# A change to a kernel

A Trainium2 kernel in raw Bass. Each change is traced through the code before it is run; then its result is given, and at the end why.

## The inputs

From the reference program:

~~~python
kernel_name = 'mk_prb_d1_jaxref_r8_7519e2'
~~~

The reference program's inputs, by name, type and shape:

~~~text
L0_attn_x: float32 [4, 1024, 128]
L0_attn_rby: float32 [3]
L0_attn_Wq: float32 [128, 128]
L0_attn_bq: float32 [128]
L0_attn_Wk: float32 [128, 128]
L0_attn_bk: float32 [128]
L0_attn_Wv: float32 [128, 128]
L0_attn_bv: float32 [128]
L0_attn_Wo: float32 [128, 128]
L0_attn_bo: float32 [128]
L0_attn_ln_gamma: float32 [128]
L0_attn_ln_beta: float32 [128]
L0_ffn_gate_w: float32 [128, 8]
L0_ffn_gate_b: float32 [8]
L0_ffn_w1: float32 [8, 128, 512]
L0_ffn_b1: float32 [8, 512]
L0_ffn_w2: float32 [8, 512, 128]
L0_ffn_b2: float32 [8, 128]
~~~

## The kernel

This version passes the check below. Parts that the changes do not touch are left out, as marked.

~~~python
from contextlib import ExitStack
import concourse.bass as bass
from concourse import mybir
F32 = mybir.dt.float32
BF16 = mybir.dt.bfloat16
F32R = mybir.dt.float32r
ALU = mybir.AluOpType
ACT = mybir.ActivationFunctionType
AX_X = mybir.AxisListType.X
P = 128
B, S, D = 4, 1024, 128
H, DK = 16, 8
NT = S // P
E, F = 8, 512
FT = F // P
CH = 512
NC = S // CH
U = 4
NG = H // U
NU = B * NG
NW = NU * NC
PARTS = 3
PROD = PARTS * PARTS * DK
KR = 96
KR2 = KR + PARTS
RING = 4
HALF = 2 * S
ITEMS = 16
LEAD = 3
PI = 3.14159265358979
PI_DOWN = 3.1415925
TILES = E * FT
CHUNKS = B * NC
LAG = 2
PARTS_STORES = PARTS * NG * 16
TAIL_STEPS = 16
ORDER = "01P23TII"
TENSION = abs(1.0 - 1.0)
PHASE = 0.1
EPS_ADAPTIVE = 0.1 * 1.2246467991473532e-16
ROUND = 1.5 * 2.0 ** 23
TWO_PI_HI = 6.28125
TWO_PI_LO = 6.283185307179586 - 6.28125
class Chain:
    def __init__(self, eng, sem):
        self.eng, self.sem, self.n, self.base, self.outer = eng, sem, 0, 0, []
    def done(self, ins):
        ins.then_inc(self.sem, 1)
        self.n += 1
    def settle(self):
        self.eng.wait_ge(self.sem, self.base + self.n)
    def link(self, ins):
        self.done(ins)
        self.settle()
    def turn(self, i, per_turn):
        self.outer.append((self.base, self.n, per_turn))
        self.base = self.base + i * per_turn
    def end_turns(self, turns):
        self.base, start, per_turn = self.outer.pop()
        assert self.n - start == per_turn, (self.n - start, per_turn)
        self.n = start + turns * per_turn
def row(vec, n=P):
    return vec.partition_broadcast(n)
def build(nc, x, rby, wqT, bq, wkT, bk, wvT, bv, woT, bo, gamma, beta, gate_w, gate_b, w1, b1T, w2, b2T,
          ident_in, freq, pos, rank_in, out):
    with ExitStack() as whole:
        def sb(ctx, name, shape, dt=F32):
            return ctx.enter_context(nc.sbuf_tensor(name, shape, dt))
        def sem(name):
            return whole.enter_context(nc.semaphore(name))
        qk_parts = nc.dram_tensor("qk_parts", (2, NU, PARTS, DK, U, S), BF16, kind="Internal").ap()
        mask_rows = nc.dram_tensor("mask_rows", (B, E, S), BF16, kind="Internal").ap()
        xp_rows = nc.dram_tensor("xp_rows", (B, S, D), F32, kind="Internal").ap()
        attn_sums = nc.dram_tensor("attn_sums", (2, B, P, S), F32, kind="Internal").ap()
        bank = whole.enter_context(nc.psum_tensor("bank", [P, 8, CH], F32))
        X = sb(whole, "X", [P, B * NT, D])
        V = sb(whole, "V", [P, B * NT, D])
# ... lines 78 to 149 left out
        max_ready = sem("max_ready")
        max_turned = sem("max_turned")
        maxT_ready = sem("maxT_ready")
        maxT_parts = sem("maxT_parts")
# ... lines 154 to 157 left out
        av_done = sem("av_done")
        sums_out = sem("sums_out")
        sums_stored = sem("sums_stored")
# ... lines 161 to 175 left out
        def two_banks(i):
            return bank[:, i:i + 2, :].rearrange("p c s -> p (c s)")
        with ExitStack() as experts:
# ... lines 179 to 184 left out
            XTH = sb(experts, "XTH", [P, B * S], F32R)
            XTL = sb(experts, "XTL", [P, B * S], F32R)
            with ExitStack() as one:
# ... lines 188 to 215 left out
                def tiles(t, b):
                    return t[:, bass.ds(b * NT, NT), :]
                def spread(t):
                    return t.unsqueeze(2).to_broadcast([P, NT, E])
                ranks = order[:].unsqueeze(1).to_broadcast([P, NT, E])
                with nc.Block() as block:
                    @block.sync
                    def _(sp):
                        xv = x.rearrange("b (t p) d -> p (b t) d", p=P)
                        for b in range(B):
                            sp.dma_start(X[:, b * NT:(b + 1) * NT, :], xv[:, b * NT:(b + 1) * NT, :]).then_inc(x_in[b], 16)
                        for dst, src in ((ident[:], ident_in), (gw[:], gate_w), (wq[:], wqT), (wk[:], wkT), (wv[:], wvT)):
                            sp.dma_start(dst, src).then_inc(weights_in, 16)
                        for dst, src in ((B1[:], b1T), (B2[:], b2T), (wo[:], woT)):
                            sp.dma_start(dst, src).then_inc(late_in, 16)
                        def move(b, first=False):
                            if not first:
                                sp.wait_ge(low_ready, 2 * b)
                            pair = bass.ds(b * (E // B), E // B)
                            sp.dma_start(raw[:, 0], w1[pair].rearrange("e d f -> d e f")).then_inc(experts_in, 16)
                            for i in range(E // B):
                                sp.dma_start(raw[:, 1, i, :].rearrange("p (t d) -> p t d", d=D),
                                             w2[bass.ds(b * (E // B) + i, 1)].rearrange(
                                                 "o (t p) d -> p (o t) d", p=P)).then_inc(experts_in, 16)
                            sp.wait_ge(xp_ready, b + 1)
                            sp.dma_start(xp_rows[bass.ds(b, 1)].rearrange("o (t p) d -> p (o t) d", p=P),
                                         xs[:]).then_inc(xp_stored, 16)
                            sp.wait_ge(maskT_ready, b + 1)
                            sp.dma_start(mask_rows[bass.ds(b, 1)].rearrange("o e s -> (o e) s"),
                                         maskT[:]).then_inc(mask_stored, 16)
                            for m, ready, stored in ((0, q_parts, q_stored), (1, k_parts, k_stored)):
                                sp.wait_ge(ready, b + 1)
                                for n in range(PARTS):
                                    for g in range(NG):
                                        rows = slice(g * U * DK, (g + 1) * U * DK)
                                        sp.dma_start(qk_parts[m, bass.ds(b * NG + g, 1), n].rearrange(
                                            "o d u s -> u (o d) s"), parts[rows, m, n, :]).then_inc(stored, 16)
                        move(0, first=True)
                        with sp.Fori(1, B) as b:
                            move(b)
                        sp.wait_ge(late_in, 3 * 16)
                        sp.wait_ge(xp_stored, B * 16)
                        sp.wait_ge(mask_stored, B * 16)
                        sp.wait_ge(q_stored, B * PARTS_STORES)
                        sp.wait_ge(k_stored, B * PARTS_STORES)
                    @block.scalar
                    def _(act):
# ... lines 263 to 273 left out
                        nc.scalar.activation(std, var, ACT.Sqrt).then_inc(std_ready, 1)
                        def front(b, first=False):
                            if not first:
                                act.wait_ge(gate_ready, b)
                                act.wait_ge(xn_split, b)
                            act.wait_ge(xn_turned, b + 1)
                            nc.scalar.copy(xnT[:], two_banks(0)).then_inc(xnT_ready, 1)
                            nc.scalar.copy(XTH[:, bass.ds(b * S, S)], two_banks(0)).then_inc(xnT_ready, 1)
                            act.wait_ge(xp_turned, b + 1)
                            nc.scalar.copy(xpT[:], two_banks(2)).then_inc(xpT_ready, 1)
                            act.wait_ge(prob_in, b + 1)
                            nc.scalar.activation(gate[:, 2], gate[:, 1], ACT.Exp).then_inc(prob_exp, 1)
# ... lines 286 to 301 left out
                            act.wait_ge(q_rest, b + 1)
                            nc.scalar.copy(parts[:, 0, 1, :], q32[:]).then_inc(q_second, 1)
                            act.wait_ge(k_rest, b + 1)
                            nc.scalar.copy(parts[:, 1, 1, :], k32[:]).then_inc(k_second, 1)
                            if not first:
                                act.wait_ge(mask_stored, b * 16)
                            act.wait_ge(mask_turned, b + 1)
                            nc.scalar.copy(maskT[:], bank[0:E, 6:8, :].rearrange("p c s -> p (c s)")).then_inc(maskT_ready, 1)
                            if not first:
                                act.wait_ge(low_ready, 2 * b)
                            act.wait_ge(experts_in, b * (3 * 16) + 3 * 16)
                            pair = bass.ds(b * (E // B), E // B)
                            nc.scalar.copy(W1H[:, pair, :], raw[:, 0]).then_inc(high_ready, 1)
                            nc.scalar.copy(W2H[:, pair, :], raw[:, 1]).then_inc(high_ready, 1)
                        front(0, first=True)
                        with act.Fori(1, B) as b:
                            front(b)
                    @block.vector
                    def _(dve):
# ... lines 321 to 368 left out
                        ch.link(v.reciprocal(rstd, rstd))
                        def normalise(b, first=False):
                            if not first:
                                dve.wait_ge(xn_turned, b)
# ... lines 373 to 379 left out
                        GATE_STEPS = 16
                        def front(b, ahead=True):
                            dve.wait_ge(xnT_ready, 2 * b + 2)
                            v.tensor_tensor(XTL[:, bass.ds(b * S, S)], xnT[:], XTH[:, bass.ds(b * S, S)].bitcast(F32),
# ... lines 384 to 421 left out
                    @block.gpsimd
                    def _(pool):
                        tt = nc.gpsimd.tensor_tensor
                        def encode(b, first=False):
                            pool.wait_ge(xn_ready, b + 1)
                            if not first:
                                pool.wait_ge(xp_turned, b)
                                pool.wait_ge(xp_stored, b * 16)
                            tt(xs[:], xc[:], pe_[:], ALU.add).then_inc(xp_ready, 1)
                        def front(b, ahead=True):
                            pool.wait_ge(k_read, 2 * b + 2)
                            tt(k32[:], k32[:], parts[:, 1, 0, :], ALU.subtract).then_inc(k_rest, 1)
                            if ahead:
                                encode(b + 1)
                            pool.wait_ge(k_second, b + 1)
                            tt(parts[:, 1, 2, :], k32[:], parts[:, 1, 1, :], ALU.subtract).then_inc(k_parts, 1)
                            pool.wait_ge(high_ready, 2 * b + 2)
                            pair = bass.ds(b * (E // B), E // B)
                            tt(W1L[:, pair, :], raw[:, 0], W1H[:, pair, :].bitcast(F32),
                               ALU.subtract).then_inc(low_ready, 1)
                            tt(W2L[:, pair, :], raw[:, 1], W2H[:, pair, :].bitcast(F32),
                               ALU.subtract).then_inc(low_ready, 1)
                        pool.wait_ge(pe_ready, 1)
                        encode(0, first=True)
                        with pool.Fori(0, B - 1) as b:
                            front(b)
                        front(B - 1, ahead=False)
                    @block.tensor
                    def _(pe):
                        mm, turned = nc.tensor.matmul, nc.tensor.transpose
                        pe.wait_ge(weights_in, 5 * 16)
                        def front(b, first=False):
                            if not first:
                                pe.wait_ge(k_read, 2 * b)
                            pe.wait_ge(xn_ready, b + 1)
                            for t in range(NT):
                                last = turned(bank[:, t // 4, (t % 4) * P:(t % 4 + 1) * P], xc[:, t, :], ident[:])
                            last.then_inc(xn_turned, 1)
                            if not first:
                                pe.wait_ge(v_read, b)
                            pe.wait_ge(xp_ready, b + 1)
                            for t in range(NT):
                                last = turned(bank[:, 2 + t // 4, (t % 4) * P:(t % 4 + 1) * P], xs[:, t, :], ident[:])
                            last.then_inc(xp_turned, 1)
                            if not first:
                                pe.wait_ge(maskT_ready, b)
                            pe.wait_ge(xnT_ready, 2 * b + 2)
                            for t in range(NT):
                                last = mm(bank[:, 7, t * E:(t + 1) * E], xnT[:, t * P:(t + 1) * P], gw[:], start=True, stop=True)
                            last.then_inc(gate_ready, 1)
                            pe.wait_ge(xpT_ready, b + 1)
                            for c in range(NC):
                                last = mm(bank[:, 4 + c, :], wq[:], xpT[:, c * CH:(c + 1) * CH], start=True, stop=True)
                            last.then_inc(q_ready, 1)
                            for c in range(NC):
                                last = mm(bank[:, c, :], wk[:], xpT[:, c * CH:(c + 1) * CH], start=True, stop=True)
                            last.then_inc(k_ready, 1)
                            for t in range(NT):
                                last = mm(bank[:, 2 + t // 4, (t % 4) * P:(t % 4 + 1) * P], xpT[:, t * P:(t + 1) * P], wv[:],
                                          start=True, stop=True)
                            last.then_inc(v_ready, 1)
                            pe.wait_ge(mask_ready, b + 1)
                            for t in range(NT):
                                last = turned(bank[0:E, 6 + t // 4, (t % 4) * P:(t % 4 + 1) * P], mask[:, t, :], ident[:])
                            last.then_inc(mask_turned, 1)
                        front(0, first=True)
                        with pe.Fori(1, B) as b:
                            front(b)
            HIDDEN = (0, 1, 6, 7)
            CREDIT_SPLIT, CREDIT_USED, CREDIT_RELU, CREDIT_SUM, CREDIT_BASE = 2, 4, 8, 2, 1
            with ExitStack() as one:
                mask_all = sb(one, "mask_all", [P, 2, E, CH], BF16)
                hid = sb(one, "hid", [P, 2, CH])
                HH = sb(one, "HH", [P, FT, CH], F32R)
                HL = sb(one, "HL", [P, FT, CH], F32R)
                masked = sb(one, "masked", [P, 2, CH])
                acc = sb(one, "acc", [P, CH])
                with nc.Block() as block:
                    @block.sync
                    def _(sp):
                        def load_mask(c):
                            b, half = c >> 1, c & 1
                            if not isinstance(c, int):
                                b = b & (B - 1)
                                sp.compute_val(b)
                                sp.compute_val(half)
                                sp.wait_ge(mask_spread, c * 16)
                                sp.wait_ge(sum_read, (c - 1) * E + CREDIT_SUM)
                            elif c:
                                sp.wait_ge(mask_spread, c * 16)
                            sp.dma_start(mask_all[:, bass.ds(half, 1)].rearrange("p o e s -> p (o e) s"),
                                         mask_rows[bass.ds(b, 1), :, bass.ds(half * CH, CH)].rearrange(
                                             "o e s -> (o e) s").partition_broadcast(P)).then_inc(mask_spread, 16)
                        load_mask(0)
                        load_mask(1)
                        with sp.Fori(2, CHUNKS) as c:
                            load_mask(c)
                        sp.wait_ge(mask_spread, CHUNKS * 16)
                    @block.scalar
                    def _(act):
                        with act.Fori(0, CHUNKS) as c:
                            for j in range(TILES):
                                e, t, n = j // FT, j % FT, c * TILES + j
                                act.wait_ge(hid_ready, n + 1)
                                act.wait_ge(hid_split, n - 1 + CREDIT_SPLIT)
                                act.wait_ge(hid_used, n - 3 + CREDIT_USED)
                                nc.scalar.activation(hid[:, j % 2, :], bank[:, HIDDEN[t], :], ACT.Relu,
                                                     bias=B1[:, e, t:t + 1]).then_inc(hid_relu, 1)
                                nc.scalar.activation(HH[:, t, :], bank[:, HIDDEN[t], :], ACT.Relu,
                                                     bias=B1[:, e, t:t + 1]).then_inc(hid_relu, 1)
                    @block.vector
                    def _(dve):
                        v = nc.vector
                        v.memset(masked[:, 0, 0:1], 0.0).then_inc(hid_split, CREDIT_SPLIT)
                        v.memset(masked[:, 0, 1:2], 0.0).then_inc(hid_used, CREDIT_USED)
                        v.memset(masked[:, 0, 2:3], 0.0).then_inc(hid_relu, CREDIT_RELU)
                        v.memset(masked[:, 0, 3:4], 0.0).then_inc(sum_read, CREDIT_SUM)
                        v.memset(masked[:, 0, 4:5], 0.0).then_inc(base_ready, CREDIT_BASE)
                        def split(c, j):
                            n = c * TILES + j
                            dve.wait_ge(hid_relu, 2 * n + 2 + CREDIT_RELU)
                            v.tensor_tensor(HL[:, j % FT, :], hid[:, j % 2, :], HH[:, j % FT, :].bitcast(F32),
                                            ALU.subtract).then_inc(hid_split, 1)
                        def take(c, e, first=False):
                            n = c * E + e
                            dve.wait_ge(hid_used, n * FT + FT + CREDIT_USED)
                            if e == 0:
                                dve.wait_ge(mask_spread, c * 16 + 16)
                                if not first:
                                    dve.wait_ge(acc_turned, c)
                            dst = acc[:] if e == 0 else masked[:, e % 2, :]
                            v.scalar_tensor_tensor(dst, bank[:, 2 + e % 2, :], B2[:, e:e + 1],
                                                   mask_all[:, bass.ds(c & 1, 1), e, :].rearrange("p o s -> p (o s)"),
                                                   ALU.add, ALU.mult).then_inc(sum_read, 1)
                        def add(c, e):
                            dve.wait_ge(sum_read, c * E + e + 1 + CREDIT_SUM)
                            if e > 1:
                                dve.wait_ge(acc_ready, c * (E - 1) + e - 1)
                            v.tensor_tensor(acc[:], acc[:], masked[:, e % 2, :], ALU.add).then_inc(acc_ready, 1)
                        def give(c):
                            dve.wait_ge(acc_turned, c + 1)
                            xt = X[:, bass.ds(c * (NT // NC), NT // NC), :]
                            v.tensor_tensor(xt, xt, bank[:, 5, :].rearrange("p (t d) -> p t d", d=D),
                                            ALU.add).then_inc(base_ready, 1)
                        def chunk(c, first=False):
                            for j in range(TILES):
                                e = j // FT
                                split(c, j)
                                if j % FT == 2 and e:
                                    take(c, e - 1, first)
                                if j % FT == 3 and e > 1:
                                    add(c, e - 1)
                                if not first and j == 2:
                                    take(c - 1, E - 1)
                                if not first and j == 3:
                                    add(c - 1, E - 1)
                                if not first and j == 7:
                                    give(c - 1)
                        dve.wait_ge(beta_added, B)
                        chunk(0, first=True)
                        with dve.Fori(1, CHUNKS) as c:
                            chunk(c)
                        take(CHUNKS - 1, E - 1)
                        add(CHUNKS - 1, E - 1)
                        give(CHUNKS - 1)
                    @block.gpsimd
                    def _(pool):
                        for b in range(B):
                            xt = X[:, b * NT:(b + 1) * NT, :]
                            nc.gpsimd.tensor_tensor(xt, xt, beta_row[:].unsqueeze(1).to_broadcast([P, NT, D]),
                                                    ALU.add).then_inc(beta_added, 1)
                    @block.tensor
                    def _(pe):
                        mm, turned = nc.tensor.matmul, nc.tensor.transpose
                        def first_weights(c, j):
                            e, t, n = j // FT, j % FT, c * TILES + j
                            pe.wait_ge(hid_relu, 2 * (n - 3) + CREDIT_RELU)
                            dst, cols, at = bank[:, HIDDEN[t], :], slice(t * P, (t + 1) * P), bass.ds(c * CH, CH)
                            mm(dst, W1H[:, e, cols], XTH[:, at], start=True, stop=False)
                            mm(dst, W1H[:, e, cols], XTL[:, at], start=False, stop=False)
                            mm(dst, W1L[:, e, cols], XTH[:, at], start=False, stop=True).then_inc(hid_ready, 1)
                        def second_weights(c, j):
                            e, t = j // FT, j % FT
                            if t == 0:
                                pe.wait_ge(sum_read, c * E + e - 1 + CREDIT_SUM)
                            pe.wait_ge(hid_split, c * TILES + j + 1 + CREDIT_SPLIT)
                            dst, cols = bank[:, 2 + e % 2, :], slice(t * P, (t + 1) * P)
                            mm(dst, W2H[:, e, cols], HH[:, t, :], start=(t == 0), stop=False)
                            mm(dst, W2H[:, e, cols], HL[:, t, :], start=False, stop=False)
                            last = mm(dst, W2L[:, e, cols], HH[:, t, :], start=False, stop=(t == FT - 1))
                            last.then_inc(hid_used, 1)
                        def turn(c):
                            pe.wait_ge(acc_ready, c * (E - 1) + E - 1)
                            pe.wait_ge(base_ready, c + CREDIT_BASE)
                            for t in range(NT // NC):
                                last = turned(bank[:, 5, t * P:(t + 1) * P], acc[:, t * P:(t + 1) * P], ident[:])
                            last.then_inc(acc_turned, 1)
                        def chunk(c, first=False):
                            for j in range(TILES):
                                first_weights(c, j)
                                if j >= LAG:
                                    second_weights(c, j - LAG)
                                elif not first:
                                    second_weights(c - 1, TILES + j - LAG)
                                if j == 5 and not first:
                                    turn(c - 1)
                        chunk(0, first=True)
                        with pe.Fori(1, CHUNKS) as c:
                            chunk(c)
                        second_weights(CHUNKS - 1, TILES - 2)
                        second_weights(CHUNKS - 1, TILES - 1)
                        turn(CHUNKS - 1)
        STEPS = NT
        WIDE = (4, 5, 0, 1)
        CREDIT_AV, CREDIT_EXP, CREDIT_ITEM, CREDIT_PAIR = STEPS, 2, 2, 1
        CREDIT_MAX, CREDIT_SUMS = PARTS * 16, 2 * U * 16
        UC = U * S
        LOADS = 2 * PARTS
        CREDIT_UNIT = LOADS * 16
        with ExitStack() as two:
            QS = sb(two, "QS", [KR2, RING * UC], BF16)
            KS = sb(two, "KS", [KR2, RING * UC], BF16)
            probs = sb(two, "probs", [P, 2, U, CH])
            VS = sb(two, "VS", [P, STEPS, U, 32])
            row_max = sb(two, "row_max", [P, ITEMS])
            neg_max = sb(two, "neg_max", [P, ITEMS])
            maxT = sb(two, "maxT", [ITEMS, P])
            zeros = sb(two, "zeros", [ITEMS, P])
            max_rest = sb(two, "max_rest", [ITEMS, P])
            max_parts = sb(two, "max_parts", [ITEMS, PARTS, P], BF16)
            sums = sb(two, "sums", [P, 2, CH])
            blank = sb(two, "blank", [KR - PROD, S], BF16)
            one_row = sb(two, "one_row", [PARTS, S], BF16)
            with nc.Block() as block:
                @block.sync
                def _(sp):
                    def ahead(*values):
                        for value in values:
                            if not isinstance(value, int):
                                sp.compute_val(value)
                    def load_unit(u):
                        slot = u & (RING - 1)
                        ahead(slot)
                        cols = bass.ds(slot * UC, UC)
                        sp.wait_ge(unit_in, u * (LOADS * 16) + CREDIT_UNIT)
                        for i in range(PARTS):
                            rows = slice(i * PARTS * DK, (i + 1) * PARTS * DK)
                            sp.dma_start(KS[rows, cols], qk_parts[1, bass.ds(u, 1)].rearrange(
                                "o n d u s -> (o n d) (u s)")).then_inc(unit_in, 16)
                            q = qk_parts[0, bass.ds(u, 1), i].rearrange("o d u s -> (o d) (u s)")
                            sp.dma_start(QS[rows, cols], q.unsqueeze(0).to_broadcast([PARTS, DK, UC])).then_inc(unit_in, 16)
                    def load_max(v):
                        slot = v & (2 * RING - 1)
                        ahead(slot)
                        sp.wait_ge(maxT_parts, v + 2)
                        sp.wait_ge(max_in, v * (PARTS * 16) + CREDIT_MAX)
                        for n in range(PARTS):
                            sp.dma_start(QS[KR + n:KR + n + 1, bass.ds(slot * HALF, HALF)],
                                         max_parts[:, n, :]).then_inc(max_in, 16)
                    def store_sums(w):
                        b, g, c = (w >> 3) & (B - 1), (w >> 1) & (NG - 1), w & (NC - 1)
                        ahead(b, g, c)
                        sp.wait_ge(sums_out, w + 1 + CREDIT_PAIR)
                        sp.wait_ge(sums_stored, w * (U * 16) + CREDIT_SUMS)
                        for u in range(U):
                            dst = attn_sums[:, bass.ds(b, 1), bass.ds(g * (U * DK) + u * DK, DK), bass.ds(c * CH, CH)]
                            sp.dma_start(dst.rearrange("m o d q -> (m o) d q"),
                                         sums[32 * u:32 * u + 2 * DK, bass.ds(c, 1), :]).then_inc(sums_stored, 16)
                    with sp.Fori(0, RING) as u:
                        load_unit(u)
                    with sp.Fori(0, LEAD) as v:
                        load_max(v)
                    load_max(LEAD)
                    with sp.Fori(0, NU - RING) as u:
                        store_sums(2 * u)
                        load_max(2 * u + (LEAD + 1))
                        store_sums(2 * u + 1)
                        ahead((u + RING) & (RING - 1))
                        sp.wait_ge(av_done, u * (NC * STEPS) + (NC * STEPS + CREDIT_AV))
                        load_unit(u + RING)
                        load_max(2 * u + (LEAD + 2))
                    with sp.Fori(2 * (NU - RING), NW - LEAD - 1) as w:
                        store_sums(w)
                        load_max(w + (LEAD + 1))
                    with sp.Fori(NW - LEAD - 1, NW) as w:
                        store_sums(w)
                    sp.wait_ge(sums_stored, NW * (U * 16) + CREDIT_SUMS)
                @block.tensor
                def _(pe):
                    mm = nc.tensor.matmul
                    def max_item(i, v):
                        if i == 0:
                            pe.wait_ge(unit_in, (v >> 1) * (LOADS * 16) + (LOADS * 16 + CREDIT_UNIT))
                        pe.wait_ge(item_read, v * ITEMS + (i - 1 + CREDIT_ITEM))
                        head, tile = i // NT, i % NT
                        at = (v & 7) * HALF + head * S
                        for c in range(NC):
                            last = mm(bank[:, 2 * (i % 2) + c, :], QS[0:KR, bass.ds(at + tile * P, P)],
                                      KS[0:KR, bass.ds(at + c * CH, CH)], start=True, stop=True)
                        last.then_inc(item_ready, 1)
                    def turn_max(v):
                        pe.wait_ge(max_ready, v + 1)
                        nc.tensor.transpose(bank[0:ITEMS, 7, 0:P], neg_max[:], ident[:]).then_inc(max_turned, 1)
                    def logits(w, t, u, wide=False, after_narrow=False):
                        if t == 0 and u == 0:
                            pe.wait_ge(max_in, (w >> 1) * (2 * PARTS * 16) + (2 * PARTS * 16 + CREDIT_MAX))
                        back = U if wide and not (after_narrow and t == 0) else 2
                        pe.wait_ge(exp_out, w * (STEPS * U) + (t * U + u + 1 - back + CREDIT_EXP))
                        at = ((w >> 1) & (RING - 1)) * UC + u * S
                        mm(bank[:, WIDE[u] if wide else 4 + u % 2, :], KS[:, bass.ds(at + t * P, P)],
                           QS[:, bass.ds(at + (w & 1) * CH, CH)], start=True, stop=True).then_inc(logits_ready, 1)
                    def product(w, t):
                        if t == 0:
                            pe.wait_ge(sums_out, w + CREDIT_PAIR)
                        pe.wait_ge(v_staged, (w >> 1) * STEPS + (t + 1))
                        pe.wait_ge(exp_out, w * (STEPS * U) + (t * U + U + CREDIT_EXP))
                        for u in range(U):
                            last = mm(bank[32 * u:32 * u + 32, 6, :], VS[:, t, u, :], probs[:, t % 2, u, :],
                                      start=(t == 0), stop=(t == STEPS - 1))
                        last.then_inc(av_done, 1)
                    def pair(w, items=True, turn=True, before=True):
                        wide = dict(wide=not items, after_narrow=turn)
                        if not items and turn:
                            pe.wait_ge(item_read, NW * ITEMS + CREDIT_ITEM)
                        for t in range(STEPS):
                            k = 0
                            for what in (ORDER if items else "01P2T3"):
                                if what in "0123":
                                    logits(w, t, int(what), **wide)
                                elif what == "I":
                                    max_item(2 * t + k, w + LEAD)
                                    k += 1
                                elif what == "P" and t:
                                    product(w, t - 1)
                                elif what == "P" and before:
                                    product(w - 1, STEPS - 1)
                                elif what == "T" and turn and t == 1:
                                    turn_max(w + (LEAD - 1))
                            if "T" not in ORDER and turn and t == 2:
                                turn_max(w + (LEAD - 1))
                    pe.wait_ge(pads_first, 2 * 16)
                    for i in range(ITEMS):
                        max_item(i, 0)
                    pe.wait_ge(pads_rest, 3 * 16)
                    with pe.Fori(1, LEAD) as v:
                        for i in range(ITEMS):
                            max_item(i, v)
                            if i == 3:
                                turn_max(v - 1)
                    pair(0, before=False)
                    with pe.Fori(1, NW - LEAD) as w:
                        pair(w)
                    pair(NW - LEAD, items=False)
                    with pe.Fori(NW - LEAD + 1, NW) as w:
                        pair(w, items=False, turn=False)
                    product(NW - 1, STEPS - 1)
                @block.scalar
                def _(act):
                    def pad(dst, src, signal):
                        rows, times = src.shape[0], dst.shape[1] // S
                        act.dma_start(dst.rearrange("p (n s) -> p n s", s=S),
                                      src[:].unsqueeze(1).to_broadcast([rows, times, S])).then_inc(signal, 16)
                    act.wait_ge(blank_ready, 2)
                    for operand in (KS, QS):
                        pad(operand[PROD:KR, 0:UC], blank, pads_first)
                    for operand in (KS, QS):
                        pad(operand[PROD:KR, UC:RING * UC], blank, pads_rest)
                    pad(KS[KR:KR2, :], one_row, pads_rest)
                    def exponentials(w, wide):
                        for t in range(STEPS):
                            act.wait_ge(av_done, w * STEPS + (t - 1 + CREDIT_AV))
                            for u in range(U):
                                act.wait_ge(logits_ready, w * (STEPS * U) + (t * U + u + 1))
                                nc.scalar.activation(probs[:, t % 2, u, :], bank[:, WIDE[u] if wide else 4 + u % 2, :],
                                                     ACT.Exp).then_inc(exp_out, 1)
                    with act.Fori(0, NW - LEAD) as w:
                        exponentials(w, wide=False)
                    with act.Fori(NW - LEAD, NW) as w:
                        exponentials(w, wide=True)
                @block.vector
                def _(dve):
                    v_ = nc.vector
                    v_.memset(blank[:], 0.0).then_inc(blank_ready, 1)
                    v_.memset(one_row[:], 1.0).then_inc(blank_ready, 1)
                    v_.memset(row_max[:, 0:1], 0.0).then_inc(item_read, CREDIT_ITEM)
                    v_.memset(row_max[:, 1:2], 0.0).then_inc(exp_out, CREDIT_EXP)
                    v_.memset(row_max[:, 2:3], 0.0).then_inc(av_done, CREDIT_AV)
                    v_.memset(row_max[:, 3:4], 0.0).then_inc(sums_stored, CREDIT_SUMS)
                    v_.memset(row_max[:, 4:5], 0.0).then_inc(max_in, CREDIT_MAX)
                    v_.memset(row_max[:, 7:8], 0.0).then_inc(unit_in, CREDIT_UNIT)
                    v_.memset(row_max[:, 5:6], 0.0).then_inc(sums_out, CREDIT_PAIR)
                    v_.memset(row_max[:, 6:7], 0.0).then_inc(maxT_parts, 1)
                    def reduce_item(i, v):
                        dve.wait_ge(item_ready, v * ITEMS + (i + 1))
                        v_.tensor_reduce(row_max[:, i:i + 1], two_banks(2 * (i % 2)), AX_X,
                                         ALU.max).then_inc(item_read, 1)
                    def negate(v):
                        dve.wait_ge(item_read, v * ITEMS + (ITEMS + CREDIT_ITEM))
                        v_.tensor_scalar(neg_max[:], row_max[:], -1.0, None, ALU.mult).then_inc(max_ready, 1)
                        dve.wait_ge(max_ready, v + 1)
                    def take_turned(v):
                        dve.wait_ge(max_turned, v + 1)
                        dve.wait_ge(maxT_parts, v + 1)
                        v_.tensor_copy(maxT[:], bank[0:ITEMS, 7, 0:P]).then_inc(maxT_ready, 1)
                    def take_sums(w):
                        dve.wait_ge(av_done, w * STEPS + (STEPS + CREDIT_AV))
                        dve.wait_ge(sums_stored, w * (U * 16) + CREDIT_SUMS - U * 16)
                        v_.tensor_copy(sums[:, bass.ds(w & 1, 1), :].rearrange("p o q -> p (o q)"),
                                       bank[:, 6, :]).then_inc(sums_out, 1)
                    def pair(w, items=True, turn=True, before=True):
                        if before:
                            take_sums(w - 1)
                        for t in range(STEPS):
                            if items:
                                reduce_item(2 * t, w + LEAD)
                            if turn and t == 2:
                                take_turned(w + (LEAD - 1))
                            if items:
                                reduce_item(2 * t + 1, w + LEAD)
                        if items:
                            negate(w + LEAD)
                    for i in range(ITEMS):
                        reduce_item(i, 0)
                    negate(0)
                    with dve.Fori(1, LEAD) as v:
                        for i in range(ITEMS):
                            reduce_item(i, v)
                            if i == 4:
                                take_turned(v - 1)
                        negate(v)
                    pair(0, before=False)
                    with dve.Fori(1, NW - LEAD) as w:
                        pair(w)
                    pair(NW - LEAD, items=False)
                    with dve.Fori(NW - LEAD, NW) as w:
                        take_sums(w)
                @block.gpsimd
                def _(pool):
                    ch = Chain(pool, pool_chain)
                    def stage_v(u, t):
                        pool.wait_ge(av_done, u * (NC * STEPS) + (t + 1))
                        pool.wait_ge(ones_set, 1)
                        at = bass.ds(((u >> 2) & (B - 1)) * NT + t, 1)
                        nc.gpsimd.tensor_copy(VS[:, t, :, 0:DK],
                                              V[:, at, bass.ds((u & (NG - 1)) * (U * DK), U * DK)].rearrange(
                                                  "p o (u d) -> p (o u) d", d=DK)).then_inc(v_staged, 1)
                    def split_max(v):
                        pool.wait_ge(maxT_ready, v + 1)
                        pool.wait_ge(max_in, v * (PARTS * 16) + CREDIT_MAX)
                        pool.wait_ge(ones_set, 1)
                        ch.link(nc.gpsimd.tensor_tensor(max_parts[:, 0, :], maxT[:], zeros[:], ALU.add))
                        ch.link(nc.gpsimd.tensor_tensor(max_rest[:], maxT[:], max_parts[:, 0, :], ALU.subtract))
                        ch.link(nc.gpsimd.tensor_tensor(max_parts[:, 1, :], max_rest[:], zeros[:], ALU.add))
                        nc.gpsimd.tensor_tensor(max_parts[:, 2, :], max_rest[:], max_parts[:, 1, :],
                                                ALU.subtract).then_inc(maxT_parts, 1)
                    nc.gpsimd.memset(zeros[:], 0.0)
                    nc.gpsimd.memset(VS[:], 1.0).then_inc(ones_set, 1)
                    for t in range(STEPS):
                        stage_v(0, t)
                    split_max(0)
                    split_max(1)
                    with pool.Fori(0, NU - 1) as u:
                        ch.turn(u, 2 * 3)
                        split_max(2 * u + 2)
                        stage_v(u + 1, 0)
                        stage_v(u + 1, 1)
                        split_max(2 * u + 3)
                        for t in range(2, STEPS):
                            stage_v(u + 1, t)
                        ch.end_turns(NU - 1)
        with ExitStack() as three:
            numer = sb(three, "numer", [P, B, S])
            denom = sb(three, "denom", [P, B, S])
            XP = sb(three, "XP", [P, B * NT, D])
            outT = sb(three, "outT", [P, 2, S])
            y = sb(three, "y", [P, 2, NT, D])
            result = sb(three, "result", [P, 2, NT, D])
            bn2 = sb(three, "bn2", [P, NT, 6])
            mean_var2 = sb(three, "mean_var2", [P, NT, 2])
            v8, s8, r8, shift = (sb(three, n, [P, 2, NT]) for n in ("v8", "s8", "r8", "shift"))
            with nc.Block() as block:
                @block.sync
                def _(sp):
                    ov = out.rearrange("b (t p) d -> b p t d", p=P)
                    for b in range(B):
                        for m, dst in ((1, denom), (0, numer)):
                            sp.dma_start(dst[:, b, :], attn_sums[m, b]).then_inc(tail_in[b], 16)
                        sp.dma_start(XP[:, b * NT:(b + 1) * NT, :],
                                     xp_rows[b].rearrange("(t p) d -> p t d", p=P)).then_inc(tail_xp[b], 16)
                    for b in range(B):
                        sp.wait_ge(result_ready, b + 1)
                        sp.dma_start(ov[b], result[:, b % 2]).then_inc(result_out, 16)
                        sp.wait_ge(result_out, b * 16 + 16)
                @block.scalar
                def _(act):
                    for b in range(B):
                        act.wait_ge(row_var, b + 1)
                        nc.scalar.activation(s8[:, b % 2], v8[:, b % 2], ACT.Sqrt).then_inc(row_std, 1)
                        act.wait_ge(row_scale, b + 1)
                        for t in range(NT):
                            last = nc.scalar.activation(y[:, b % 2, t, :], y[:, b % 2, t, :], ACT.Identity,
                                                        bias=shift[:, b % 2, t:t + 1], scale=r8[:, b % 2, t:t + 1])
                        last.then_inc(row_norm, NT)
                @block.tensor
                def _(pe):
                    for b in range(B):
                        pe.wait_ge(outT_ready, b + 1)
                        if b >= 2:
                            pe.wait_ge(y_ready, b - 1)
                        for t in range(NT):
                            last = nc.tensor.matmul(bank[:, 2 * (b % 2) + t // 4, (t % 4) * P:(t % 4 + 1) * P],
                                                    outT[:, b % 2, t * P:(t + 1) * P], wo[:], start=True, stop=True)
                        last.then_inc(proj_ready, 1)
                @block.vector
                def _(dve):
                    v = nc.vector
                    ch = Chain(dve, tail_chain)
                    def divide(b):
                        dve.wait_ge(tail_in[b], 32)
                        if b >= 2:
                            dve.wait_ge(proj_ready, b - 1)
                        ch.link(v.reciprocal(denom[:, b, :], denom[:, b, :]))
                        v.scalar_tensor_tensor(outT[:, b % 2, :], numer[:, b, :], OUT_FACTOR, denom[:, b, :],
                                               ALU.mult, ALU.mult).then_inc(outT_ready, 1)
                    def statistics(b):
                        dve.wait_ge(proj_ready, b + 1)
                        dve.wait_ge(xpb_ready, b + 1)
                        if b >= 2:
                            dve.wait_ge(result_ready, b - 1)
                        h = b % 2
                        v.tensor_tensor(y[:, h], two_banks(2 * h).rearrange("p (t d) -> p t d", d=D),
                                        XP[:, b * NT:(b + 1) * NT, :], ALU.add).then_inc(y_ready, 1)
                        dve.wait_ge(y_ready, b + 1)
                        for t in range(NT):
                            ch.done(v.bn_stats(bn2[:, t, :], y[:, h, t, :]))
                        ch.settle()
                        for t in range(NT):
                            ch.done(v.bn_aggr(mean_var2[:, t, :], bn2[:, t, :]))
                        ch.settle()
                        v.tensor_scalar(v8[:, h], mean_var2[:, :, 1], LN_EPS, None, ALU.add).then_inc(row_var, 1)
                    def scale_rows(b):
                        h = b % 2
                        dve.wait_ge(row_std, b + 1)
                        ch.link(v.reciprocal(r8[:, h], s8[:, h]))
                        ch.link(v.tensor_tensor(r8[:, h], r8[:, h], v8[:, h], ALU.mult))
                        ch.link(v.tensor_tensor(r8[:, h], r8[:, h], s8[:, h], ALU.add))
                        ch.link(v.tensor_scalar(r8[:, h], r8[:, h], 0.5, None, ALU.mult))
                        ch.link(v.reciprocal(r8[:, h], r8[:, h]))
                        v.scalar_tensor_tensor(shift[:, h], mean_var2[:, :, 0], -1.0, r8[:, h], ALU.mult,
                                               ALU.mult).then_inc(row_scale, 1)
                        dve.wait_ge(row_scale, b + 1)
                    def gammas(b):
                        h = b % 2
                        dve.wait_ge(row_norm, (b + 1) * NT)
                        v.tensor_tensor(y[:, h], y[:, h], gam_row[:].unsqueeze(1).to_broadcast([P, NT, D]),
                                        ALU.mult).then_inc(gam_done, 1)
                    divide(0)
                    for b in range(B):
                        statistics(b)
                        if b + 1 < B:
                            divide(b + 1)
                        scale_rows(b)
                        if b:
                            gammas(b - 1)
                    gammas(B - 1)
                @block.gpsimd
                def _(pool):
                    tt = nc.gpsimd.tensor_tensor
                    def residual(b):
                        pool.wait_ge(tail_xp[b], 16)
                        xp = XP[:, b * NT:(b + 1) * NT, :]
                        tt(xp, xp, bo_row[:].unsqueeze(1).to_broadcast([P, NT, D]), ALU.add).then_inc(xpb_ready, 1)
                    residual(0)
                    residual(1)
                    for b in range(B):
                        if b + 2 < B:
                            residual(b + 2)
                        if b >= 2:
                            pool.wait_ge(result_out, (b - 1) * 16)
                        pool.wait_ge(gam_done, b + 1)
                        tt(result[:, b % 2], y[:, b % 2], X[:, b * NT:(b + 1) * NT, :], ALU.add).then_inc(result_ready, 1)
def kernel(**inputs):
# ... lines 1004 to 1006 left out
    def take(name):
        return np.asarray(inputs[name])
    nc = bacc.Bacc("TRN2", target_bir_lowering=False, num_devices=1)
    laid = {
        "x": take("L0_attn_x"), "rby": take("L0_attn_rby"),
# ... lines 1012 to 1025 left out
    for name, a in laid.items():
        arrays[f"in_{name}"] = np.ascontiguousarray(a)
        args.append(nc.dram_tensor(f"in_{name}", arrays[f"in_{name}"].shape, mybir.dt.from_np(a.dtype),
                                   kind="ExternalInput").ap())
    out = nc.dram_tensor("out_0", (B, S, D), F32, kind="ExternalOutput").ap()
# ... lines 1031 to 1033 left out
~~~

## The check

Each version is built for the chip and then run in the instruction-level simulator with its race detector on. The run must end, and the outputs must be finite and agree with the reference within bounds. A version can fail by a data race, a semaphore race, a deadlock, NaN or inf, wrong values, a read of memory that it has not written, or a refusal by the build. The simulator fills memory that was never written with NaN and refuses most reads of bytes that still belong to an earlier tile.

## Change 1, to the kernel above

~~~diff
--- before.py
+++ after.py
@@ -633,7 +633,7 @@
                         turn(CHUNKS - 1)
         STEPS = NT
         WIDE = (4, 5, 0, 1)
-        CREDIT_AV, CREDIT_EXP, CREDIT_ITEM, CREDIT_PAIR = STEPS, 2, 2, 1
+        CREDIT_AV, CREDIT_EXP, CREDIT_ITEM, CREDIT_PAIR, CREDIT_TURNED = STEPS, 2, 2, 1, 1
         CREDIT_MAX, CREDIT_SUMS = PARTS * 16, 2 * U * 16
         UC = U * S
         LOADS = 2 * PARTS
@@ -721,6 +721,7 @@
                         last.then_inc(item_ready, 1)
                     def turn_max(v):
                         pe.wait_ge(max_ready, v + 1)
+                        pe.wait_ge(maxT_ready, v + CREDIT_TURNED)
                         nc.tensor.transpose(bank[0:ITEMS, 7, 0:P], neg_max[:], ident[:]).then_inc(max_turned, 1)
                     def logits(w, t, u, wide=False, after_narrow=False):
                         if t == 0 and u == 0:
@@ -787,17 +788,35 @@
                     for operand in (KS, QS):
                         pad(operand[PROD:KR, UC:RING * UC], blank, pads_rest)
                     pad(KS[KR:KR2, :], one_row, pads_rest)
-                    def exponentials(w, wide):
+                    def take_turned(v):
+                        act.wait_ge(max_turned, v + 1)
+                        act.wait_ge(maxT_parts, v + 1)
+                        nc.scalar.copy(maxT[:], bank[0:ITEMS, 7, 0:P]).then_inc(maxT_ready, 1)
+                    def take_sums(w):
+                        act.wait_ge(av_done, w * STEPS + (STEPS + CREDIT_AV))
+                        act.wait_ge(sums_stored, w * (U * 16) + CREDIT_SUMS - U * 16)
+                        nc.scalar.copy(sums[:, bass.ds(w & 1, 1), :].rearrange("p o q -> p (o q)"),
+                                       bank[:, 6, :]).then_inc(sums_out, 1)
+                    def exponentials(w, wide=False, turn=True, before=True):
                         for t in range(STEPS):
                             act.wait_ge(av_done, w * STEPS + (t - 1 + CREDIT_AV))
                             for u in range(U):
                                 act.wait_ge(logits_ready, w * (STEPS * U) + (t * U + u + 1))
                                 nc.scalar.activation(probs[:, t % 2, u, :], bank[:, WIDE[u] if wide else 4 + u % 2, :],
                                                      ACT.Exp).then_inc(exp_out, 1)
-                    with act.Fori(0, NW - LEAD) as w:
-                        exponentials(w, wide=False)
-                    with act.Fori(NW - LEAD, NW) as w:
-                        exponentials(w, wide=True)
+                                if before and t == 0 and u == 1:
+                                    take_sums(w - 1)
+                                if turn and t == 2 and u == 1:
+                                    take_turned(w + (LEAD - 1))
+                    for v in range(LEAD - 1):
+                        take_turned(v)
+                    exponentials(0, before=False)
+                    with act.Fori(1, NW - LEAD) as w:
+                        exponentials(w)
+                    exponentials(NW - LEAD, wide=True)
+                    with act.Fori(NW - LEAD + 1, NW) as w:
+                        exponentials(w, wide=True, turn=False)
+                    take_sums(NW - 1)
                 @block.vector
                 def _(dve):
                     v_ = nc.vector
@@ -811,6 +830,7 @@
                     v_.memset(row_max[:, 7:8], 0.0).then_inc(unit_in, CREDIT_UNIT)
                     v_.memset(row_max[:, 5:6], 0.0).then_inc(sums_out, CREDIT_PAIR)
                     v_.memset(row_max[:, 6:7], 0.0).then_inc(maxT_parts, 1)
+                    v_.memset(row_max[:, 8:9], 0.0).then_inc(maxT_ready, CREDIT_TURNED)
                     def reduce_item(i, v):
                         dve.wait_ge(item_ready, v * ITEMS + (i + 1))
                         v_.tensor_reduce(row_max[:, i:i + 1], two_banks(2 * (i % 2)), AX_X,
@@ -819,42 +839,10 @@
                         dve.wait_ge(item_read, v * ITEMS + (ITEMS + CREDIT_ITEM))
                         v_.tensor_scalar(neg_max[:], row_max[:], -1.0, None, ALU.mult).then_inc(max_ready, 1)
                         dve.wait_ge(max_ready, v + 1)
-                    def take_turned(v):
-                        dve.wait_ge(max_turned, v + 1)
-                        dve.wait_ge(maxT_parts, v + 1)
-                        v_.tensor_copy(maxT[:], bank[0:ITEMS, 7, 0:P]).then_inc(maxT_ready, 1)
-                    def take_sums(w):
-                        dve.wait_ge(av_done, w * STEPS + (STEPS + CREDIT_AV))
-                        dve.wait_ge(sums_stored, w * (U * 16) + CREDIT_SUMS - U * 16)
-                        v_.tensor_copy(sums[:, bass.ds(w & 1, 1), :].rearrange("p o q -> p (o q)"),
-                                       bank[:, 6, :]).then_inc(sums_out, 1)
-                    def pair(w, items=True, turn=True, before=True):
-                        if before:
-                            take_sums(w - 1)
-                        for t in range(STEPS):
-                            if items:
-                                reduce_item(2 * t, w + LEAD)
-                            if turn and t == 2:
-                                take_turned(w + (LEAD - 1))
-                            if items:
-                                reduce_item(2 * t + 1, w + LEAD)
-                        if items:
-                            negate(w + LEAD)
-                    for i in range(ITEMS):
-                        reduce_item(i, 0)
-                    negate(0)
-                    with dve.Fori(1, LEAD) as v:
+                    with dve.Fori(0, NW) as v:
                         for i in range(ITEMS):
                             reduce_item(i, v)
-                            if i == 4:
-                                take_turned(v - 1)
                         negate(v)
-                    pair(0, before=False)
-                    with dve.Fori(1, NW - LEAD) as w:
-                        pair(w)
-                    pair(NW - LEAD, items=False)
-                    with dve.Fori(NW - LEAD, NW) as w:
-                        take_sums(w)
                 @block.gpsimd
                 def _(pool):
                     ch = Chain(pool, pool_chain)
@@ -866,7 +854,7 @@
                                               V[:, at, bass.ds((u & (NG - 1)) * (U * DK), U * DK)].rearrange(
                                                   "p o (u d) -> p (o u) d", d=DK)).then_inc(v_staged, 1)
                     def split_max(v):
-                        pool.wait_ge(maxT_ready, v + 1)
+                        pool.wait_ge(maxT_ready, v + 1 + CREDIT_TURNED)
                         pool.wait_ge(max_in, v * (PARTS * 16) + CREDIT_MAX)
                         pool.wait_ge(ones_set, 1)
                         ch.link(nc.gpsimd.tensor_tensor(max_parts[:, 0, :], maxT[:], zeros[:], ALU.add))
~~~

### Trace

1. The diff, hunk by hunk.
 - A new constant `CREDIT_TURNED = 1`.
 - `turn_max(v)` on PE gains `pe.wait_ge(maxT_ready, v + CREDIT_TURNED)`. It touches PSUM bank 7 and neg_max.
 - `take_turned` (bank 7 to maxT) and `take_sums` (bank 6 to sums) move from DVE to ACT. They sit inside `exponentials`, with a prologue of takes 0 and 1 and an epilogue `take_sums(NW - 1)`.
 - A DVE memset of `row_max[:, 8:9]` increments maxT_ready by 1.
 - DVE keeps only `reduce_item` and `negate`, in `Fori(0, NW)`. Its waits on max_turned, maxT_parts, av_done and sums_stored disappear.
 - Pool's `split_max(v)` now waits for `v + 1 + CREDIT_TURNED`.

2. Counts: NW = 32, ITEMS = 16, STEPS = 8, LEAD = 3. DVE reduces v = 0..31. PE issues v = 0, then 1 and 2, then w + 3 for w = 0..28, which is 3..31, so both sides have 32 groups. `take_turned` runs for 0 and 1, for 2 in pair 0, 3..30 in pairs 1..28, and 31 in pair 29. PE turns 0 and 1 in the prologue and 2..31 in pairs 0..29, the same set. `take_sums` runs for 0..27 in pairs 1..28, 28 in pair 29, 29 and 30 in pairs 30 and 31, and 31 at the end, so each of 0..31 is taken once.

3. Legality. ACT may read PSUM and write SBUF. `maxT` and `sums` are F32 by the default of `sb`, and bank is F32. `nc.scalar.copy` from PSUM at a register-held destination already occurs in `front` for XTH. `bank[0:ITEMS, 7, 0:P]` starts at partition 0, like maxT. All 128 partitions of bank 6 are written by the four 32-partition products before the copy.

4. Does the removed DVE wait on max_turned leave neg_max open? Formerly `take_turned(v)` on DVE stood before `negate(v + 1)`, so the transpose had read neg_max before it was overwritten. Now `negate(v+1)` waits only for its own reductions, the last of which waits `item_ready >= (v+1)*16 + 16`. In the prologue `turn_max(v - 1)` comes at i == 3, so items 4..15 of group v follow it on PE. In pair w, T comes at t == 1 before the two I's, so items 2..15 of group w + 3 follow `turn_max(w + 2)`. The Trainium skill's TensorE page says that matmuls start and complete in program order, and a transpose is a matmul in that mode. Item 15's increment therefore proves the transpose finished. For v = 31 there is no later negate. This closes through `last.then_inc(item_ready, 1)`.

5. Bank 7, write after read. `turn_max(0)` waits maxT_ready >= 1, the DVE credit. `turn_max(1)` waits 2, credit plus take 0. `turn_max(31)` waits 32, credit plus takes 0..30. Each transpose follows the ACT copy of the preceding one. The copy waits `max_turned >= v + 1`, so ACT and PE never meet in bank 7.

6. maxT. Pool's `split_max(0)` waits 2 and `split_max(31)` waits 33, so take v has landed. Take v waits `maxT_parts >= v + 1`: the DVE credit of 1 and splits 0..v-1. The final increment of a split comes after the linked operations that read maxT. Neither direction is open.

7. Could the credit be replaced by another increment? On maxT_ready, ACT's first increment needs `max_turned >= 1`, which needs PE's wait on the credit. The second needs split 0. On sums_out, `product(0, 0)` waits 1 and `take_sums(0)` needs all of pair 0's products, so the DVE credit precedes ACT's first increment. `store_sums(0)` waits 2, credit plus take 0. The change of incrementing engine leaves each wait with one meaning.

8. Bank 6 and sums. `take_sums(w)` waits `av_done >= 8w + 16`, that is 8 of credit and all products through pair w. `product(w, 0)` waits `sums_out >= w + 1`, takes 0..w-1. For the two slots of sums, take 2 waits sums_stored 192, which is 128 plus store 0's 64. Can store 1's DMAs help fill that count? `store_sums(1)` itself waits 192 before it issues, so the stores are serial and the partial counts do not mix.

9. Can ACT, now blocking inside `exponentials`, lock PE at `take_sums`? Pair 1, t = 0: PE issues logits 0 and 1. Logit 0 needs exp_out 32 + 1 and logit 1 needs 32 + 2, both already present from pair 0 and the credit. Then comes `product(0, 7)`, needing exp_out 34, which is pair 0 complete. ACT does exponentials 0 and 1, then waits av_done 16, met by that product. `product(1, 0)` needs take 0, which does not depend on later exponentials. PE's `logits(1, 0, 2)` needs only exp_out 35. Placing the take after u == 1 matches P after logits 1. In wide pairs the string "01P2T3" keeps that order, and in pair 29 at t = 0 `back` is 2. The end has `product(31, 7)` before `take_sums(31)`.

10. `take_sums(w-1)` in pair w also needs store w-3. Sync reaches `store_sums(2u)` after `load_max(2u+3)`, whose take is in pair 2u+1, two pairs before the need in 2u+3. It reaches `store_sums(2u+1)` after `load_max(2u+4)`, whose take is in pair 2u+2, while the need is in 2u+4. Split 2u+4 follows pool's `stage_v(u+1, 7)`, which needs 16u + 16 real products: the last is `product(2u+1, 7)`, in pair 2u+2 at t = 0, before that pair's take at t = 2. Split 2u+4 also needs load 2u+3 done, earlier on sync. No cycle forms.

11. Can `take_turned` lock? In pair w, ACT reaches it after exp(2, 1). PE's turn comes at t = 1 after the logits; it needs `negate(w+2)`, whose items were issued in pair w-1, and take w+1, done in pair w-1. The maxT_parts wait needs split w+1. For w = 2u+2 that is split 2u+3, behind `stage_v(u+1, 1)`, which needs `product(2u+1, 1)`: past. For w = 2u+1 it is split 2u+2, behind stages that need pairs through 2u-1: past. The needed load w is already required by the logits. Pair 2 needs loads 2 and 3; take 3 is in pair 1 at t = 2, and split 3 is behind `stage_v(1, 1)`, needing real product 10, `product(1, 1)`, which PE issues at t = 2 without ACT's later steps: it needs exp_out for t = 1 only. PE's next logits may wait, but the product stands before them. Closed.

12. Prologue: ACT issues its pads before `take_turned(0)`, so PE's pad waits are served. Take 1 needs split 0, preceded by `stage_v(0, 0..7)`, whose waits 1..8 the av_done credit of 8 meets. PE needs `maxT_ready >= 2` for turn 1, met by take 0.

13. The memset of `row_max[:, 8:9]` precedes item 8's reduction on the same engine. Does the overlap of two writes matter? It does not: `reduce_item(8, 0)` waits for PE's item 8, and that item waits item_read >= 9, which is the credit of 2 and reductions 0..6, issued on DVE after the memset. `negate` waits for all sixteen reductions before reading, so the 0.0 never enters a maximum. `reduce_item(0, v+1)` follows the `max_ready` wait after negate.

14. Wide pairs reuse banks 0 and 1. `pe.wait_ge(item_read, NW * ITEMS + CREDIT_ITEM)` is 514, which DVE's 512 reductions and the credit of 2 reach. Copying on ACT keeps fp32 bits closely enough for the sums and maxima.

15. Weighing: no fault stands. The riskiest new access is `negate(v+1)` overwriting neg_max without a max_turned wait; it is closed by PE's order of `turn_max` before later items and by `dve.wait_ge(item_ready, ...)`. The next is ACT blocking at `take_sums`, closed by P's position after logits 1. The forecast is a pass.

Verdict before the run: it passes the check (chance of passing: 91 in 100).

### Result

The version passed the check.

## Why change 1 passed

A near version failed with a data race:

~~~text
PsumBankConflict: PSUM bank conflict (core 0): PE WRITE(bank) and the earlier Activation READ(bank) both use PSUM bank 7, partitions 0-31, and nothing orders them: the earlier instruction is Activation instruction #585 and engine PE is only synchronized with Activation instructions through #579.
Prior Instruction I-4743 : ACT TensorCopy wait:S[maxT_parts]>=1 out=[dt.float32@maxT_set:[[128, 16], [1, 128]]] in=[dt.float32@bank_set+3584:[[4096, 16], [1, 128]]]  update:S[maxT_ready]++1
[cut]
~~~

From that version to this one:

~~~diff
--- before.py
+++ after.py
@@ -634,5 +634,5 @@
         STEPS = NT
         WIDE = (4, 5, 0, 1)
-        CREDIT_AV, CREDIT_EXP, CREDIT_ITEM, CREDIT_PAIR = STEPS, 2, 2, 1
+        CREDIT_AV, CREDIT_EXP, CREDIT_ITEM, CREDIT_PAIR, CREDIT_TURNED = STEPS, 2, 2, 1, 1
         CREDIT_MAX, CREDIT_SUMS = PARTS * 16, 2 * U * 16
         UC = U * S
@@ -722,4 +722,5 @@
                     def turn_max(v):
                         pe.wait_ge(max_ready, v + 1)
+                        pe.wait_ge(maxT_ready, v + CREDIT_TURNED)
                         nc.tensor.transpose(bank[0:ITEMS, 7, 0:P], neg_max[:], ident[:]).then_inc(max_turned, 1)
                     def logits(w, t, u, wide=False, after_narrow=False):
@@ -830,4 +831,5 @@
                     v_.memset(row_max[:, 5:6], 0.0).then_inc(sums_out, CREDIT_PAIR)
                     v_.memset(row_max[:, 6:7], 0.0).then_inc(maxT_parts, 1)
+                    v_.memset(row_max[:, 8:9], 0.0).then_inc(maxT_ready, CREDIT_TURNED)
                     def reduce_item(i, v):
                         dve.wait_ge(item_ready, v * ITEMS + (i + 1))
@@ -853,5 +855,5 @@
                                                   "p o (u d) -> p (o u) d", d=DK)).then_inc(v_staged, 1)
                     def split_max(v):
-                        pool.wait_ge(maxT_ready, v + 1)
+                        pool.wait_ge(maxT_ready, v + 1 + CREDIT_TURNED)
                         pool.wait_ge(max_in, v * (PARTS * 16) + CREDIT_MAX)
                         pool.wait_ge(ones_set, 1)
~~~

The weak place is PSUM bank 7. The change moves its reader, `take_turned`, from DVE to ACT. In the kernel before the change, DVE ran `take_turned(v - 1)` before `negate(v)`. PE's `pe.wait_ge(max_ready, v + 1)` therefore also covered the copy of the previous transpose. For turn 1, with the copy on ACT, max_ready says nothing about take 0.

The line that keeps the order is `pe.wait_ge(maxT_ready, v + CREDIT_TURNED)`. Turn 0 needs only the credit of 1, and turn 1 needs 2, which includes take 0. Turn 31 needs 32, which is the credit and takes 0..30. The DVE memset supplies the credit, and Pool's wait is raised by the same 1.

The near version lacks exactly these lines. Its message names ACT's read of bank 7, I-4743, waiting `maxT_parts>=1`, which is take 0. PE's write is not named by id; it is likely `turn_max(1)`. "nothing orders them" is the missing wait.

The rule comes from the message and the Trainium skill's PSUM page: a TensorE write and a ScalarE access to one bank and quadrant must be ordered, since the hardware does not arbitrate. A chip run of either version is not run.

The trace in hindsight. Step 5 decided it: each transpose waits for the ACT copy of the one before, with 1, 2 and 32 recounting correctly. Step 4 correctly closes the other side, neg_max, through later items on PE and `item_ready`. One phrase of step 11 is too wide: the turn comes "after the logits" only under `ORDER`, since in pair 29 the string "01P2T3" puts T before logit 3. Its waits there still point to pair 28, so the conclusion holds. The pass settles, in the simulator only, the lock doubts of steps 9 to 12 and the accuracy remark in step 14, "closely enough". The trace named no fault.

To carry over. When a PSUM read moves to another engine, check whether the writer's wait covered that read only through the old engine's program order. If so, the writer needs a wait that proves the moved read complete, such as one on that read's own semaphore, with credits and every other waiter recounted.
